# A change to a kernel

A Trainium2 kernel in raw Bass. Each change is traced through the code before it is run; then its result is given, and at the end why.

## The inputs

From the reference program:

~~~python
kernel_name = 'mk_adaln_ffn_d2_seqx_r8_b57a33'
~~~

The reference program's inputs, by name, type and shape:

~~~text
x: float32 [128, 32, 512]
cond_128: float32 [128, 128]
fside_S_0: float32 [32]
L0_cond_weight: float32 [32, 8, 9]
L0_cond_c_weight: float32 [32, 128]
L0_ffn_W_gate: float32 [512, 8]
L0_ffn_b_gate: float32 [8]
L0_ffn_W_e: float32 [8, 512, 512]
L0_ffn_b_e: float32 [8, 512]
L1_cond_W0: float32 [128, 128]
L1_cond_b0: float32 [128]
L1_cond_W1: float32 [128, 128]
L1_cond_b1: float32 [128]
L1_cond_W2: float32 [128, 8]
L1_cond_b2: float32 [8]
L1_cond_weight: float32 [8, 32, 32, 1]
L1_cond_bias_k: float32 [8, 32]
L1_ffn_qweight: int32 [64, 512]
L1_ffn_scales: float32 [512, 1]
L1_ffn_zeros: float32 [512, 1]
L1_ffn_bias: float32 [512]
~~~

## The kernel

This version passes the check below. Parts that the changes do not touch are left out, as marked.

~~~python
from contextlib import ExitStack
import numpy as np
import concourse.bass as bass
from concourse import mybir
F32 = mybir.dt.float32
BF16 = mybir.dt.bfloat16
F32R = mybir.dt.float32r
I32 = mybir.dt.int32
U32 = mybir.dt.uint32
ALU = mybir.AluOpType
ACT = mybir.ActivationFunctionType
AX = mybir.AxisListType
P = 128
N, C, L = 128, 32, 512
SUB = P // C
NG = N // SUB
TAPS, PAD, CG = 9, 4, 8
PH = L // P
B = 32
MH = P // B
SHIFTS = 3
KW = TAPS + 2 * (PH - 1)
E = 8
REGION = P + N * C
NT = (2 * N * C - E) // P + E
SURE = 2 * N * C // P
U = 4
XR = 4
FR = 8
DEPTH = 3
DR = 8
LK = L + 2
NO_PAIR = 1 << 20
EARLY = 8
AHEAD = 4
PRIMED = 4
BLOCKS = N * C // P
RS = B + 2
RK = 2 * B + 6
def live(i, n):
    return not isinstance(i, int) or 0 <= i < n
def wait(eng, sem, value):
    if not isinstance(value, int) or value > 0:
        eng.wait_ge(sem, value)
def stepped(eng, step, first, lo, hi, last):
    assert (hi - lo) % U == 0 and lo % U == 0
    for i in range(first, lo):
        step(i, i % U)
    with eng.Fori(0, (hi - lo) // U) as k:
        base = k * U + lo
        for j in range(U):
            step(base + j, j)
    for i in range(hi, last):
        step(i, i % U)
def unrolled(step, first, last):
    for i in range(first, last):
        step(i, i % U)
def ring_count(i, j, ring):
    return (i - j % ring) * (16 // ring) + 16
def build_program(nc, x, cond, fside, conv_w, ctx_w, w_gate, b_gate, w_e, b_e,
                  w0, b0, w1, b1, w2, b2, mix_w, mix_b, qweight, scales, zeros, bias, out):
    ctx = ExitStack()
    with ctx:
        def sb(name, shape, dt=F32):
            return ctx.enter_context(nc.sbuf_tensor(name, shape, dt))
        def sem(name):
            return ctx.enter_context(nc.semaphore(name))
        def dram(name, shape):
            return nc.dram_tensor(name, shape, F32, kind="Internal").ap()
# ... lines 70 to 80 left out
        token_rows = rows_r[0:RK, :]
        mix_bd = sb("mix_bd", [P, NG, P])
        wq = sb("wq", [P, 4, L], F32R)
        scale_bc = sb("scale_bc", [P, L])
        zero_bc = sb("zero_bc", [P, L])
        bias_bc = sb("bias_bc", [P, L])
        xt = sb("xt", [P, XR, L])
        x_quad = [xt[i * C:(i + 1) * C, :, :] for i in range(XR)]
        ring_a = sb("ring_a", [P, 2, L])
        phases = sb("phases", [P, 2, SUB, P + 2])
        lT = sb("lT", [P, AHEAD, L])
        hT = lT[:, 2:4, :]
        token_list = sb("token_list", [P, U, LK])
        htok = token_list[:, :, 0:L]
        ring_b = sb("ring_b", [P, U, L])
        orow_list = sb("orow_list", [P, 2, LK])
        orow = orow_list[:, :, 0:L]
        ident = sb("ident", [P, P])
        before = sb("before", [P, P], BF16)
        ones = sb("ones", [P, P], BF16)
        wconv = sb("wconv", [P, SHIFTS, PH, C])
        wg = sb("wg", [P, PH, E + P])
        bg_bc = sb("bg_bc", [P, E])
        iota_e = sb("iota_e", [P, E])
        region = sb("region", [P, E])
# ... lines 106 to 199 left out
        bank = [ctx.enter_context(nc.psum_tensor(f"bank{i}", [P, 512], F32)) for i in range(4)]
        ps_both = ctx.enter_context(nc.psum_tensor("bank45", [P, 2, 512], F32))
        bank += [ps_both[:, 0, :], ps_both[:, 1, :]]
        bank += [ctx.enter_context(nc.psum_tensor(f"bank{i}", [P, 512], F32)) for i in (6, 7)]
# ... lines 204 to 209 left out
        pads_ready = sem("pads_ready")
        consts = sem("consts")
        mixbd_zero = sem("mixbd_zero")
# ... lines 213 to 219 left out
        gate_ident = sem("gate_ident")
# ... lines 221 to 225 left out
        we_in = sem("we_in")
        x_in = [sem(f"x_in{i}") for i in range(XR)]
        dve_taps = sem("dve_taps")
        act_taps = sem("act_taps")
        wT_done = sem("wT_done")
        wconv_ready = sem("wconv_ready")
        condT_done = sem("condT_done")
        condT_ready = sem("condT_ready")
        ctx_mm = sem("ctx_mm")
        gate_sum = sem("gate_sum")
        ctx_ready = sem("ctx_ready")
        gbias_ready = sem("gbias_ready")
        deq = sem("deq")
        act_split = sem("act_split")
        dve_split = sem("dve_split")
        conv_done = sem("conv_done")
        hT_ready = sem("hT_ready")
        tok_done = sem("tok_done")
        tok_ready = sem("tok_ready")
        logit_ready = sem("logit_ready")
        top_ready = sem("top_ready")
        topi_ready = sem("topi_ready")
        expert_ready = sem("expert_ready")
        chosen1_ready = sem("chosen1_ready")
        chosen_ready = sem("chosen_ready")
# ... lines 251 to 267 left out
        lT_ready = sem("lT_ready")
# ... lines 269 to 292 left out
        N_CONSTS = 16
        WARM_START = 8
        N_RANK = 10
        N_NIBBLES = N_RANK + 3 + 2 + 4 * 2
        N_DEQ = N_NIBBLES + 3 + 3 + 3
        zeros_t = orow_list[:, 0, :]
        lo1, hi1 = U, NG // 2
        mlp_first = NG - 2 * U
        snap = hi1
        counted = snap - 1
        N_EARLY = 19
        lo2, hi2 = 2 * U, NT // U * U - 2 * U
        block = ctx.enter_context(nc.Block())
        def filled_by(g):
            return EARLY + E * (g + 2)
        def y_of(g):
            return htok[:, g, :] if g < PRIMED else y_t[:, g % U, :]
        def pick_taps(copy, phases_of, taps_ready):
            for t in range(SHIFTS):
                for p in phases_of:
                    k0 = PH * t - p + PH - 1
                    ins = copy(wsel[:, t * PH + p, :, :], wfull[:, :, k0:k0 + PH].rearrange("o i q -> o q i"))
                ins.then_inc(taps_ready, 1)
        def split_phase(copy, q, jq, jb):
            return copy(phases[q * C:(q + 1) * C, jb, :, 1:P + 1],
                        x_quad[jq].rearrange("c s (l q) -> c q s l", q=PH)[:, q, :, :])
        @block.sync
        def _(sp):
            sp.dma_start(x_quad[0], x_sub[0]).then_inc(x_in[0], 16)
            sp.wait_ge(wfull_zero, 1)
            for s in range(2):
                rows = slice(s * CG, (s + 1) * CG)
                sp.dma_start(wfull[rows, rows, PH - 1:PH - 1 + TAPS], conv_w[rows]).then_inc(convw_in, 16)
            sp.dma_start(cond_sb[:, :], cond).then_inc(cond_in, 16)
            sp.dma_start(cw_sb[:, :], ctx_w).then_inc(cond_in, 16)
            for g in range(1, XR):
                sp.dma_start(x_quad[g], x_sub[g]).then_inc(x_in[g], 16)
            for s in range(SUB):
                sp.dma_start(fs_col[s * C:(s + 1) * C, :], fside.rearrange("(c a) -> c a", a=1)).then_inc(fs_in, 16)
            def load_we(e):
                return sp.dma_start(we[:, bass.ds(e, 1), :, :].rearrange("m a p n -> m (a p n)"),
                                    w_e[bass.ds(e, 1)].rearrange("a (m p) n -> m (a p n)", p=PH)).then_inc(we_in, 16)
            def zero_head(e):
                return sp.dma_start(lists_d[bass.ds(e * REGION, P), :], zeros_t).then_inc(head_out, 16)
            sp.wait_ge(consts, N_CONSTS)
            load_we(0)
            zero_head(0)
            with sp.Fori(0, NG // XR - 1) as k:
                for j in range(XR):
                    sp.wait_ge(act_split, k * XR + j + 1)
                    sp.wait_ge(dve_split, k * XR + j + 1)
                    sp.dma_start(x_quad[j], x_sub[bass.ds(k * XR + XR + j, 1)].rearrange("a c s l -> c (a s) l")).then_inc(x_in[j], 16)
                load_we(k + 1)
                zero_head(k + 1)
            sp.wait_ge(early, N_EARLY)
            for j, s in enumerate(scattered):
                sp.wait_ge(s, 32 * len(range(j, counted, U)))
            row_reg = sp.alloc_register("row_reg")
            def list_step(s, j):
                a = s + U
                if live(a, NT):
                    ja = j
                    if isinstance(a, int) and a == EARLY:
                        sp.wait_ge(head_out, 16 * E)
                        for i, scat in enumerate(scattered):
                            sp.wait_ge(scat, 32 * len(range(i, NG, U)))
                        sp.wait_ge(tab_ready, 2)
                    if isinstance(a, int) and a < EARLY:
                        sp.reg_load(row_reg, tab_early[0:1, 0, a:a + 1])
                    else:
                        sp.reg_load(row_reg, tab[0:1, bass.ds(a - EARLY, 1)])
                    row = sp.snap(row_reg, min_val=0, max_val=E * REGION - P)
                    if isinstance(a, int) and a < XR:
                        sp.wait_ge(act_split, NG)
                        sp.wait_ge(dve_split, NG)
                    else:
                        wait(sp, lT_ready, a - XR + 1)
                        wait(sp, pair_ready, a - XR + 1)
                    for mh in range(MH):
                        sp.dma_start(xt[mh * B:(mh + 1) * B, ja, :].rearrange("r (h n) -> r h n", h=MH),
                                     lists_d[bass.ds(row, P), mh * P:(mh + 1) * P].rearrange("(h r) n -> r h n", r=B)
                                     ).then_inc(list_in[ja], 16)
                    sp.dma_start(keys[:, ja, :], lists_d[bass.ds(row, P), L:LK]).then_inc(list_in[ja], 16)
            for s in range(-U, 20):
                list_step(s, s % U)
                if s >= 16:
                    g = s - 16
                    sp.dma_start(htok[:, g, :], x_g[g]).then_inc(x3_in[g % XR], 16)
            stepped(sp, list_step, 20, 20, hi2 - U, NT - U)
            def load_x(a):
                sp.dma_start(xt[:, a % XR, :], x_g[a]).then_inc(x3_in[a % XR], 16)
            def load_pairs(a):
                sp.dma_start(found[:, a % FR, :, :], pairs_g[a]).then_inc(pairs_in[a % FR], 16)
            sp.wait_ge(lT_ready, NT)
            load_x(PRIMED)
            sp.wait_ge(exp_done, NT)
            for g in range(PRIMED, PRIMED + DEPTH):
                for i, done in enumerate(result_out):
                    sp.wait_ge(done, 16 * len(range(i, min(filled_by(g), NT), U)))
                load_pairs(g)
                if g + 1 < PRIMED + DEPTH:
                    load_x(g + 1)
            def row_step(g, j):
                sp.wait_ge(out_ready, g + 1)
                sp.dma_start(out_g[g], orow[:, j % 2, :]).then_inc(out_out[j % 2], 16)
                a = g + PRIMED + DEPTH
                if a < NG:
                    wait(sp, ya_ready, a - XR + 1)
                    load_x(a)
                    wait(sp, y_ready, a - FR + 1)
                    load_pairs(a)
# ... lines 404 to 407 left out
        def _(pool):
# ... lines 409 to 413 left out
            for edge in (0, P + 1):
                pool.memset(phases[:, :, :, edge:edge + 1], 0.0).then_inc(pads_ready, 1)
            for p in range(PH):
                pool.tensor_copy(wg[:, p, E:], ident[:, :]).then_inc(gate_ident, 1)
            pool.memset(before[:, :], 1.0).then_inc(consts, 1)
            pool.wait_ge(consts, 1)
            pool.dma_start(wg[:, :, 0:E], w_gate.rearrange("(m p) e -> m p e", p=PH)).then_inc(gate_in, 16)
            pool.affine_select(out=before[:, :], in_=before[:, :], compare_op=ALU.is_ge, fill=0.0, base=-1,
                               pattern=[[1, P]], channel_multiplier=-1).then_inc(consts, 1)
            pool.memset(ones[:, :], 1.0).then_inc(consts, 1)
            exact = dict(allow_small_or_imprecise_dtypes=True)
            pool.iota(iota_e[:, :], pattern=[[1, E]], base=0, channel_multiplier=0, **exact).then_inc(consts, 1)
            pool.iota(region[:, :], pattern=[[REGION, E]], base=P, channel_multiplier=0, **exact).then_inc(consts, 1)
            pool.iota(base[:, :], pattern=[[REGION, E]], base=P, channel_multiplier=0, **exact).then_inc(consts, 1)
            pool.iota(lane[:, :], pattern=[[0, 1]], base=0, channel_multiplier=1, **exact).then_inc(consts, 1)
            pool.iota(lane_i[:, :], pattern=[[0, 1]], base=0, channel_multiplier=1).then_inc(consts, 1)
            pool.memset(zero_row[:, :], 0.0).then_inc(consts, 1)
            pool.memset(prefix[:, :, :], 0.0).then_inc(consts, 1)
            pool.iota(slot_e[:, :, :], pattern=[[1, EARLY], [0, E]], base=0, channel_multiplier=0, **exact).then_inc(consts, 1)
            pool.memset(one_row[:, :], 1.0).then_inc(consts, 1)
            pool.iota(block_i, pattern=[[1, BLOCKS], [0, E]], base=1, channel_multiplier=0, **exact).then_inc(consts, 1)
            pool.memset(orow_list[:, 0, 0:L], 0.0).then_inc(consts, 1)
            pool.memset(orow_list[:, 0, L:LK], float(NO_PAIR)).then_inc(consts, 1)
            pool.iota(expert_of[:, :, 0:1], pattern=[[2 * P, NG], [0, 1]], base=0, channel_multiplier=2, **exact).then_inc(consts, 1)
            for dst, src in ((w0_sb[:, :], w0), (w1_sb[:, :], w1), (w2_sb[:, :], w2),
                             (b0_sb[:, :], b0.rearrange("(n a) -> n a", a=1)),
                             (b1_sb[:, :], b1.rearrange("(n a) -> n a", a=1)),
                             (b2_bc[:, :], b2.rearrange("(a e) -> a e", a=1).to_broadcast((P, E))),
                             (mixw_sb, mix_w.rearrange("k o i a -> k (o i a)")),
                             (mixb_w[:, :], mix_b)):
                pool.dma_start(dst, src).then_inc(mlp_in, 16)
            pool.memset(mix_bd[:, :, :], 0.0).then_inc(mixbd_zero, 1)
            def scatter_step(g, j):
                wait(pool, tok_ready, g + 1)
                wait(pool, key_ready, g + 1)
                wait(pool, rowi_ready, g + 1)
                pool.sem_inc(scatter_go, 1)
                for k in range(2):
                    pool.indirect_dma_start(lists_d, bass.IndirectOffsetOnAxis(ap=row_i[:, j, k:k + 1], axis=0),
                                            token_list[:, j, :], None, bounds_check=E * REGION - 1,
                                            oob_is_err=False).then_inc(scattered[j], 16)
            stepped(pool, scatter_step, 0, lo1, hi1, NG)
            pool.memset(token_rows.bitcast(F32), 1.0).then_inc(mixb_one, 1)
            for s in range(NT):
                pool.wait_ge(result_ready, s + 1)
                pool.wait_ge(pair_ready, s + 1)
                if s == EARLY:
                    for i, done in enumerate(result_out):
                        pool.wait_ge(done, 16 * len(range(i, EARLY, U)))
                pool.sem_inc(scatter2_go, 1)
                pool.indirect_dma_start(pairs_d, bass.IndirectOffsetOnAxis(ap=pair_i[:, s % DR:s % DR + 1], axis=0),
                                        ring_b[:, s % U, :], None, bounds_check=2 * N * C - 1,
                                        oob_is_err=False).then_inc(result_out[s % U], 16)
                for g in range(PRIMED):
                    if s == filled_by(g) + 2:
                        pool.wait_ge(deq, N_DEQ)
                        for i, done in enumerate(result_out):
                            pool.wait_ge(done, 16 * len(range(i, filled_by(g), U)))
                        wait(pool, y_ready, g - 1)
                        pool.dma_start(pairs_first[:, g % 2, :, :], pairs_g[g]).then_inc(first_in[g], 16)
        @block.scalar
        def _(act):
            act.wait_ge(wfull_zero, 1)
            for s in range(2, C // CG):
                rows = slice(s * CG, (s + 1) * CG)
                act.dma_start(wfull[rows, rows, PH - 1:PH - 1 + TAPS], conv_w[rows]).then_inc(convw_in, 16)
            act.dma_start(bg_bc[:, :], b_gate.rearrange("(a e) -> a e", a=1).to_broadcast((P, E))).then_inc(bg_in, 16)
            act.wait_ge(ident_ready, 2)
            act.copy(g0[:, 0:1], ident[:, 0:1])
            act.wait_ge(convw_in, 16 * (C // CG))
            pick_taps(act.copy, range(PH // 2, PH), act_taps)
            def step1(g, j):
                if live(g, NG):
                    wait(act, conv_done, g + 1)
                    wait(act, tok_done, g - 1)
                    act.copy(hT[:, j % 2, :].rearrange("m (p s o) -> m s p o", p=PH, s=SUB),
                             ps_conv[j % 2][:, :].rearrange("m (s p o) -> m s p o", s=SUB, p=PH)).then_inc(hT_ready, 1)
                a = g + 2
                if live(a, NG):
                    ja = (j + 2) % U
                    wait(act, x_in[ja], ring_count(a, ja, XR))
                    wait(act, conv_done, a - 1)
                    for q in range(PH // 2, PH):
                        ins = split_phase(act.copy, q, ja, j % 2)
                    ins.then_inc(act_split, 1)
                b = g - 2
                if live(b, NG):
                    jb = (j - 2) % U
                    wait(act, expert_ready, b + 1)
                    act.copy(token_list[:, jb, L:LK],
                             expert_of[:, bass.ds(b, 1), 0:2].rearrange("p a k -> p (a k)")).then_inc(key_ready, 1)
                a = g - 1
                if live(a, NG):
                    ja = (j - 1) % U
                    wait(act, partial_ready, a + 1)
                    wait(act, scattered[ja], (a - ja) * (32 // U))
                    if isinstance(g, int) and a == 0:
                        act.wait_ge(ctx_ready, SUB)
                    rows = htok[:, ja, :].rearrange("t (h b q l) -> t b q h l", h=MH, b=2, q=2)
                    for b in range(2):
                        ins = act.activation(rows[:, b, :, :, :],
                                             ps_both[:, b, 0:2 * (E + P)].rearrange("t (q n) -> t q n", q=2)[:, :, E:].rearrange("t q (h l) -> t q h l", h=MH),
                                             ACT.Identity, bias=ctx_col[:, bass.ds(a, 1)])
                    ins.then_inc(tok_ready, 1)
                if isinstance(g, int) and hi1 + 2 <= g < hi1 + 6:
                    e = slice((g - hi1 - 2) * 2, (g - hi1 - 2) * 2 + 2)
                    act.dma_start(be_bc[:, e, :].rearrange("p e n -> p (e n)"),
                                  b_e[e].rearrange("(a e) n -> a (e n)", a=1).to_broadcast((P, 2 * L))).then_inc(be_in, 16)
                if isinstance(g, int) and g >= mlp_first:
# ... lines 523 to 529 left out
                    if g == mlp_first + 3:
                        act.wait_ge(mlp_ev, 5)
                        act.activation(att_x[:, :], att[:, :], ACT.Exp, accum_out=att_s[:, 0:1]).then_inc(mlp_ev, 1)
            act.wait_ge(pads_ready, 2)
            stepped(act, step1, -2, lo1, hi1, NG + 2)
            act.wait_ge(mlp_mm, 7)
            def step2(s, j):
                a = s
                if live(a, NT):
                    wait(act, sum_ready, a + 1)
                    wait(act, result_out[j], (a - j) * (16 // U))
                    act.activation(ring_b[:, j, :], ring_a[:, j % 2, :], ACT.Relu, scale=0.5).then_inc(result_ready, 1)
            def store_mix():
                act.wait_ge(mlp_ev, 11)
                act.wait_ge(mixb_split, 3)
                act.dma_start(mixb_d[0], mixb_hi[:, :].bitcast(F32)).then_inc(mix_out, 16)
                act.dma_start(mixb_d[1], mixb_lo[:, :].bitcast(F32)).then_inc(mix_out, 16)
                act.dma_start(mix_d, mix_sb[:, :, :]).then_inc(mix_out, 16)
            def load_mix_bias():
                act.wait_ge(mix_out, 48)
                act.wait_ge(mixb_one, 1)
                for half in range(2):
                    pair = 2 * B + 2 * half
                    act.dma_start(token_rows[pair:pair + 2, :].bitcast(F32),
                                  mixb_d[half:half + 1].rearrange("a n c -> a (n c)").to_broadcast((2, N * C))).then_inc(mix_in, 16)
            def load_mix(s):
                act.wait_ge(mixbd_zero, 1)
                rows = slice(s * C, (s + 1) * C)
                act.dma_start(mix_bd[rows, :, rows],
                              mix_d.rearrange("(g s) i o -> s i g o", s=SUB)[s]).then_inc(mix_in, 16)
            for s in range(lo2):
                step2(s, s % U)
                act.dma_start(words[s:P:8, :, :], qweight.rearrange("(q w) n -> w q n", q=PH)).then_inc(q_in, 16)
                if s == 1:
                    act.dma_start(scale_bc[:, :], scales.rearrange("n a -> a n").to_broadcast((P, L))).then_inc(q_in, 16)
                if s == 3:
# ... lines 566 to 576 left out
            def step3(g, j):
                if live(g, NG):
                    wait(act, terms_done, g + 1)
                    act.copy(token_rows[0:RS, g * P:(g + 1) * P], ps_terms[j % 2][0:RS, 0:P]).then_inc(thigh_ready, 1)
                a = g + 1
                if live(a, NG):
                    ja = (j + 1) % 2
                    wait(act, mixed_done, a + 1)
                    wait(act, lin_done, a - 1)
                    act.copy(high[:, ja, :], ps_mix[ja][:, :]).then_inc(high_ready, 1)
            stepped(act, step2, 28, 28, hi2, hi2)
            for s in range(hi2, NT):
                step2(s, s % U)
                if s == 60:
                    step3(-1, U - 1)
                if s == 63:
                    step3(0, 0)
            unrolled(step3, 1, NG)
        @block.vector
        def _(dve):
            def split_x(a, ja):
                wait(dve, x_in[ja], ring_count(a, ja, XR))
                wait(dve, conv_done, a - 1)
                for q in range(PH // 2):
                    ins = split_phase(dve.tensor_copy, q, ja, ja % 2)
                ins.then_inc(dve_split, 1)
            dve.memset(wfull[:, :, :], 0.0).then_inc(wfull_zero, 1)
            dve.wait_ge(convw_in, 16 * (C // CG))
            pick_taps(dve.tensor_copy, range(PH // 2), dve_taps)
            split_x(0, 0)
            for t in range(SHIFTS):
                dve.wait_ge(wT_done, t + 1)
                dve.tensor_copy(wconv[:, t, :, :].rearrange("k p o -> k (p o)"), ps_w[t][:, 0:P]).then_inc(wconv_ready, 1)
            dve.wait_ge(condT_done, 2)
            dve.tensor_copy(condT[:, :], ps_misc[:, 0:N]).then_inc(condT_ready, 1)
            dve.tensor_copy(cwT[:, :, :], ps_misc[:, N:N + C].rearrange("k (a c) -> k a c", a=1).to_broadcast((P, SUB, C))).then_inc(condT_ready, 1)
            deqs = [0]
            def deq_step(ins):
                deqs[0] += 1
                ins.then_inc(deq, 1)
                dve.wait_ge(deq, deqs[0])
            def odd_even():
                deq_step(dve.tensor_scalar(odd_i[:, :], lane_i[:, :], 1, None, ALU.bitwise_and))
                deq_step(dve.tensor_copy(odd[:, :], odd_i[:, :]))
                deq_step(dve.tensor_scalar(even[:, :], odd[:, :], -1.0, 1.0, ALU.mult, ALU.add))
            def nibble_shifts():
                dve.wait_ge(q_in, 16 * (8 + 3))
                deq_step(dve.tensor_scalar(nib_shift[:, :], lane_i[:, :], 7, None, ALU.bitwise_and))
                deq_step(dve.tensor_scalar(nib_shift[:, :], nib_shift[:, :], 2, None, ALU.logical_shift_left))
            def nibbles(first):
                nibble = orow[:, 1, :].bitcast(I32)
                for q in (first, first + 1):
                    deq_step(dve.tensor_scalar(nibble, words[:, q, :], nib_shift[:, 0:1], 15, ALU.logical_shift_right, ALU.bitwise_and))
                    deq_step(dve.tensor_copy(wq[:, q, :], nibble))
            def rank_masks():
                deq_step(dve.tensor_scalar(ones_r[:, :], zero_row[:, :], 1.0, None, ALU.add))
                deq_step(dve.tensor_scalar(cls_i[:, :], lane_i[:, :], 1, None, ALU.logical_shift_right))
                deq_step(dve.tensor_copy(cls_p[:, :], cls_i[:, :]))
                deq_step(dve.tensor_scalar(term[:, 3:4], cls_p[:, :], 0.0, -1.0, ALU.is_equal, ALU.mult))
                deq_step(dve.tensor_scalar(term[:, 0:1], cls_p[:, :], float(B // 2), -1.0, ALU.is_equal, ALU.mult))
                deq_step(dve.tensor_tensor(term[:, 0:1], term[:, 0:1], term[:, 3:4], ALU.add))
                deq_step(dve.tensor_scalar(term[:, 1:2], cls_p[:, :], float(B), None, ALU.is_equal))
                deq_step(dve.tensor_scalar(term[:, 3:4], cls_p[:, :], float(B + 1), None, ALU.is_equal))
                deq_step(dve.tensor_tensor(term[:, 1:2], term[:, 1:2], term[:, 3:4], ALU.add))
                deq_step(dve.tensor_scalar(term[:, 2:3], cls_p[:, :], float(B + 2), None, ALU.is_equal))
# ... lines 642 to 644 left out
            def rank_sums():
                dve.wait_ge(colsum_done, 1)
                deq_step(dve.tensor_tensor(full, ps_low[0][0:RK, :], scale_bc[0:RK, :], ALU.mult))
                deq_step(dve.scalar_tensor_tensor(full, zero_bc[0:RK, :], float(-L), full, ALU.mult, ALU.add))
                deq_step(dve.tensor_scalar(full, full, term[0:RK, 1:2], None, ALU.mult))
            def rank_rows():
                deq_step(dve.scalar_tensor_tensor(full, zero_bc[0:RK, :], term[0:RK, 0:1], full, ALU.mult, ALU.add))
                deq_step(dve.scalar_tensor_tensor(full, bias_bc[0:RK, :], term[0:RK, 2:3], full, ALU.mult, ALU.add))
                deq_step(dve.tensor_copy(full_high.bitcast(F32R), full))
            def rank_split():
                deq_step(dve.tensor_tensor(full_low, full, full_high, ALU.subtract))
                deq_step(dve.tensor_scalar(full, full_high, even[0:RK, 0:1], None, ALU.mult))
                deq_step(dve.scalar_tensor_tensor(terms_w[:, :], full_low, odd[0:RK, 0:1], full, ALU.mult, ALU.add))
            split_x(1, 1)
            dve.wait_ge(consts, N_CONSTS)
            def context_columns():
                dve.wait_ge(ctx_mm, 1)
                dve.wait_ge(fs_in, 16 * SUB)
                for s in range(SUB):
                    rows = slice(s * C, (s + 1) * C)
                    dve.tensor_scalar(ctx_col[rows, :], ps_misc[rows, 0:N].rearrange("p (g s) -> p s g", s=SUB)[:, s, :],
                                      fs_col[rows, 0:1], None, ALU.add).then_inc(ctx_ready, 1)
                dve.wait_ge(gate_sum, 1)
                dve.wait_ge(ctx_ready, SUB)
                dve.tensor_tensor(gate_bias[:, :, :], ctx_col[:, :].rearrange("p (g a) -> p g a", a=1).to_broadcast((P, NG, E)),
                                  bank[0][:, 0:E].rearrange("p (a e) -> p a e", a=1).to_broadcast((P, NG, E)), ALU.mult).then_inc(gbias_ready, 1)
                dve.wait_ge(gbias_ready, 1)
                dve.wait_ge(bg_in, 16)
                dve.tensor_tensor(gate_bias[:, :, :], gate_bias[:, :, :],
                                  bg_bc[:, :].rearrange("p (a e) -> p a e", a=1).to_broadcast((P, NG, E)), ALU.add).then_inc(gbias_ready, 1)
# ... lines 675 to 690 left out
            def step1(g, j):
# ... lines 692 to 695 left out
                if live(g, NG):
                    wait(dve, conv_done, g + 1)
                if isinstance(g, int) and g == 0:
                    context_columns()
# ... lines 700 to 733 left out
                if live(a, NG):
                    wait(dve, topi_ready, a + 1)
                    dve.tensor_scalar(expert_of[:, bass.ds(a, 1), 1:3].rearrange("p a k -> p (a k)"), topi[:, 0:2], 0.0, None, ALU.add).then_inc(expert_ready, 1)
                    wait(dve, expert_ready, a + 1)
                    e1, e2 = (expert_of[:, bass.ds(a, 1), 1 + k:2 + k].rearrange("p a k -> p (a k)") for k in range(2))
                    dve.tensor_scalar(chosen1[:, :], iota_e[:, :], e1, None, ALU.is_equal).then_inc(chosen1_ready, 1)
                    wait(dve, chosen1_ready, a + 1)
                    wait(dve, rank_done, a - 3)
                    dve.scalar_tensor_tensor(chosen[:, ja, :], iota_e[:, :], e2, chosen1[:, :], ALU.is_equal, ALU.add).then_inc(chosen_ready, 1)
            n_early = [0]
            def early_op(*stage):
                for ins in stage:
                    ins.then_inc(early, 1)
                n_early[0] += len(stage)
            def early_wait():
                dve.wait_ge(early, n_early[0])
            def early_table(step):
                if step == 0:
                    dve.wait_ge(base_ready, counted)
# ... lines 753 to 790 left out
                             dve.tensor_scalar(slot_expert[:, 0:EARLY], early_sum[:, 1, :], -1.0, None, ALU.add))
            def step1_late(g, j):
                step1(g, j)
                if snap <= g <= snap + 10:
                    early_table(g - snap)
            def transpose_list(a, ja):
                wait(dve, list_in[ja], (a - ja) * (80 // XR) + 80)
                wait(dve, exp_done, a - AHEAD + 1)
                dve.transpose(lT[:, ja, :].rearrange("m (p h r) -> m h p r", p=PH, h=MH),
                              xt[:, ja, :].rearrange("r (h p l) -> r h p l", h=MH, p=PH)).then_inc(lT_ready, 1)
                wait(dve, result_out[ja], 16 * ((a - DR - ja) // U + 1))
                dve.scalar_tensor_tensor(pair_i[:, a % DR:a % DR + 1], keys[:, ja, 1:2], slot_expert[:, a:a + 1],
                                         keys[:, ja, 0:1], ALU.not_equal, ALU.add).then_inc(pair_ready, 1)
            def add_bias(s, j):
                if isinstance(s, int) and s < EARLY:
                    expert = dve.value_load(tab_early[0:1, 1, s:s + 1], min_val=0, max_val=E - 1)
                else:
                    expert = dve.value_load(tab[1:2, bass.ds(s - EARLY, 1)], min_val=0, max_val=E - 1)
                wait(dve, exp_done, s + 1)
                wait(dve, result_ready, s - 1)
                dve.tensor_tensor(ring_a[:, j % 2, :], ps_exp[j % 2][:, :],
                                  be_bc[:, bass.ds(expert, 1), :].rearrange("p a n -> p (a n)"), ALU.add).then_inc(sum_ready, 1)
            stepped(dve, step1, 0, lo1, hi1, hi1)
            for g in range(hi1, NG - 2):
                step1_late(g, g % U)
            assert n_early[0] == N_EARLY
# ... lines 817 to 831 left out
            def then(*stage):
                for ins in stage:
                    ins.then_inc(table, 1)
                n[0] += len(stage)
                dve.wait_ge(table, n[0])
# ... lines 837 to 865 left out
            def copy_mix(k):
                dve.wait_ge(mlp_mm, 5 + k)
                src = ps_kernels[k][:, :].rearrange("n (o i) -> n i o", i=C)
                dve.tensor_copy(mix_sb[:, :, k * 16:k * 16 + 16], src).then_inc(mlp_ev, 1)
            def split_mix_bias():
                dve.wait_ge(mlp_mm, 7)
                dve.tensor_copy(mixb_sb[:, :], ps_misc[:, 0:C]).then_inc(mixb_split, 1)
                dve.tensor_copy(mixb_hi[:, :], ps_misc[:, 0:C]).then_inc(mixb_split, 1)
                dve.wait_ge(mixb_split, 2)
                dve.tensor_tensor(mixb_lo[:, :], mixb_sb[:, :], mixb_hi[:, :].bitcast(F32), ALU.subtract).then_inc(mixb_split, 1)
# ... lines 876 to 883 left out
            def step2(s, j):
                if live(s + AHEAD - 2, NT):
                    transpose_list(s + AHEAD - 2, (j + AHEAD - 2) % U)
                if isinstance(s, int) and s in side_work:
                    side_work[s]()
                if live(s, NT):
                    add_bias(s, j)
            def step3(g, j):
# ... lines 892 to 897 left out
                if PRIMED <= a < NG:
                    wait(dve, x3_in[ja], ring_count(a, ja, XR))
                    wait(dve, pairs_in[a % FR], (a - PRIMED) // FR * 16 + 16)
                    wait(dve, out_ready, a - 3)
                    dve.tensor_tensor(y_t[:, ja, :], xt[:, ja, :], found[:, a % FR, 0, :], ALU.add).then_inc(ya_ready, 1)
                if live(c, NG):
                    wait(dve, lin_done, c + 1)
# ... lines 905 to 919 left out
            def first_y(g):
                def add_pairs():
                    dve.wait_ge(x3_in[g % XR], 16)
                    dve.wait_ge(first_in[g], 16)
                    dve.tensor_tensor(htok[:, g, :], htok[:, g, :], pairs_first[:, g % 2, 0, :], ALU.add).then_inc(ya_ready, 1)
                    dve.wait_ge(ya_ready, g + 1)
                    dve.scalar_tensor_tensor(htok[:, g, :], htok[:, g, :], 1.0, pairs_first[:, g % 2, 1, :], ALU.mult, ALU.add,
                                             accum_out=ysum[:, g:g + 1]).then_inc(y_ready, 1)
                return add_pairs
            def first_low():
                dve.wait_ge(mix_in, 16 * (2 + SUB))
                step3(-1, U - 1)
            side_work = {6: split_mix_bias, 9: rank_masks, 10: odd_even, 11: nibble_shifts, 12: lambda: nibbles(0), 13: lambda: nibbles(2),
                         17: rank_sums, 18: rank_rows, 19: rank_split, 61: first_low, 64: lambda: step3(0, 0)}
            for g in range(PRIMED):
                side_work[filled_by(g) + 5] = first_y(g)
            unrolled(step2, 6, NT)
            assert deqs[0] == N_DEQ
            unrolled(step3, 1, NG + 2)
        @block.tensor
        def _(pe):
            def warm_up(times):
                for _ in range(times):
                    pe.transpose(bank[0][:, 0:P], ident[:, :], ident[:, :])
            pe.wait_ge(ident_ready, 2)
            warm_up(WARM_START)
            pe.wait_ge(cond_in, 32)
            pe.transpose(ps_misc[:, 0:N], cond_sb[:, :], ident[:, :]).then_inc(condT_done, 1)
            pe.transpose(ps_misc[:, N:N + C], cw_sb[:, :], ident[0:C, 0:C]).then_inc(condT_done, 1)
            for t in range(SHIFTS):
                pe.wait_ge(dve_taps, t + 1)
                pe.wait_ge(act_taps, t + 1)
                for p in range(PH):
                    mm = pe.transpose(ps_w[t][:, p * C:(p + 1) * C],
                                      wsel[:, t * PH + p, :, :].rearrange("o q i -> o (q i)"), ident[0:C, 0:C])
                mm.then_inc(wT_done, 1)
            def context_products():
                pe.wait_ge(condT_ready, 2)
                pe.matmul(ps_misc[:, 0:N], cwT[:, :, :].rearrange("k s c -> k (s c)"), condT[:, :], start=True, stop=True).then_inc(ctx_mm, 1)
                pe.wait_ge(gate_in, 16)
                pe.wait_ge(consts, N_CONSTS)
                for p in range(PH):
                    mm = pe.matmul(bank[0][:, 0:E], one_row[:, 0:1].to_broadcast((P, P)), wg[:, p, 0:E],
                                   start=(p == 0), stop=(p == PH - 1))
                mm.then_inc(gate_sum, 1)
            def mix_layers(step):
                if step == 0:
                    pe.wait_ge(mlp_in, 16 * 8)
                    pe.matmul(ps_misc[:, 0:N], w0_sb[:, :], condT[:, :], start=True, stop=True).then_inc(mlp_mm, 1)
                if step == 1:
                    pe.wait_ge(mlp_ev, 1)
                    pe.matmul(ps_misc[:, 0:N], w1_sb[:, :], g0[:, :], start=True, stop=True).then_inc(mlp_mm, 1)
                if step == 2:
                    pe.wait_ge(mlp_ev, 2)
                    pe.matmul(ps_misc[:, 0:E], g1[:, :], w2_sb[:, :], start=True, stop=True).then_inc(mlp_mm, 1)
                if step == 4:
                    pe.wait_ge(mlp_ev, 8)
                    pe.transpose(ps_misc[0:E, 0:N], att_n[:, :], ident[:, :]).then_inc(mlp_mm, 1)
                if step == NG + 1 - mlp_first:
                    pe.wait_ge(mlp_ev, 9)
                    for k in range(2):
                        pe.matmul(ps_kernels[k][:, :], attT[:, :], mixw_sb[:, k * 512:(k + 1) * 512], start=True, stop=True).then_inc(mlp_mm, 1)
                    pe.matmul(ps_misc[:, 0:C], attT[:, :], mixb_w[:, :], start=True, stop=True).then_inc(mlp_mm, 1)
            def count_ranks(a, ja):
                wait(pe, chosen_ready, a + 1)
                wait(pe, base_ready, a)
                pe.matmul(ps_rank[:, 0:E], before[:, :], chosen[:, ja, :], start=True, stop=True)
                pe.matmul(ps_rank[:, E:2 * E], ones[:, :], chosen[:, ja, :], start=True, stop=True).then_inc(rank_done, 1)
            def gate_and_rows(a, ja):
                wait(pe, hT_ready, a + 1)
                wait(pe, partial_ready, a)
                wait(pe, tok_ready, a)
                if isinstance(a, int) and a == 0:
                    pe.wait_ge(gate_in, 16)
                    pe.wait_ge(gate_ident, PH)
                    pe.wait_ge(consts, N_CONSTS)
                for p in range(PH):
                    cols = slice(p % 2 * (E + P), (p % 2 + 1) * (E + P))
                    mm = pe.matmul(ps_both[:, p // 2, cols], hT[:, ja % 2, p * P:(p + 1) * P], wg[:, p, :], start=True, stop=True)
                mm.then_inc(tok_done, 1)
            def step1(g, j):
                if live(g, NG):
                    wait(pe, act_split, g + 1)
                    wait(pe, dve_split, g + 1)
                    wait(pe, hT_ready, g - 1)
                    if isinstance(g, int) and g == 0:
                        pe.wait_ge(wconv_ready, SHIFTS)
                    for s in range(SUB):
                        for t in range(SHIFTS):
                            mm = pe.matmul(ps_conv[j % 2][:, s * P:(s + 1) * P], phases[:, j % 2, s, t:t + P],
                                           wconv[:, t, :, :].rearrange("k p o -> k (p o)"),
                                           start=(t == 0), stop=(t == SHIFTS - 1))
                    mm.then_inc(conv_done, 1)
                if isinstance(g, int) and g == 0:
                    context_products()
                for_rank = (count_ranks, g - 2, (j - 2) % U)
                for_gate = (gate_and_rows, g - 1, (j - 1) % U)
                last = isinstance(g, int) and g == NG
                for part, a, ja in (for_gate, for_rank) if last else (for_rank, for_gate):
                    if live(a, NG):
                        part(a, ja)
# ... lines 1021 to 1023 left out
            def product(s, j):
                if isinstance(s, int) and s < EARLY:
                    expert = pe.value_load(tab_early[0:1, 1, s:s + 1], min_val=0, max_val=E - 1)
                else:
                    expert = pe.value_load(tab[1:2, bass.ds(s - EARLY, 1)], min_val=0, max_val=E - 1)
                wait(pe, lT_ready, s + 1)
                wait(pe, sum_ready, s - 1)
                for p in range(PH):
                    mm = pe.matmul(ps_exp[j % 2][:, :], lT[:, j, p * P:(p + 1) * P],
                                   we[:, bass.ds(expert, 1), p, :].rearrange("m a n -> m (a n)"),
                                   start=(p == 0), stop=(p == PH - 1))
                mm.then_inc(exp_done, 1)
            def step2(s, j):
                if isinstance(s, int) and s >= SURE:
# ... lines 1038 to 1040 left out
                    with pe.Else():
                        pe.wait_ge(exp_done, s)
                        pe.wait_ge(lT_ready, s + 1)
                        pe.sem_inc(exp_done, 1)
                else:
                    product(s, j)
                if isinstance(s, int) and s == 15:
                    pe.wait_ge(deq, N_NIBBLES)
                    for q in range(PH):
                        mm = pe.matmul(ps_low[0][0:RK, :], ones_r[:, :], wq[:, q, :], start=(q == 0), stop=(q == 3))
                    mm.then_inc(colsum_done, 1)
            gate_and_rows(NG - 1, (NG - 1) % U)
            pe.wait_ge(early, N_EARLY)
            pe.wait_ge(we_in, 16 * E)
            product(0, 0)
            count_ranks(NG - 2, (NG - 2) % U)
            product(1, 1)
            count_ranks(NG - 1, (NG - 1) % U)
            mix_layers(NG + 1 - mlp_first)
            for s in range(2, 5):
                product(s, s % U)
            pe.wait_ge(tab_ready, 1)
            pe.transpose(ps_misc[0:3, 256:256 + P], tab_f[:, :], ident[:, :]).then_inc(tab_done, 1)
            pe.matmul(ps_misc[:, 256 + P:256 + 2 * P], tab_f[:, 1:2].to_broadcast((P, P)), ident[:, :], start=True, stop=True).then_inc(tab_done, 1)
            for s in range(5, EARLY):
                product(s, s % U)
            pe.wait_ge(tab_ready, 2)
            def mix_group(a):
                wait(pe, y_ready, a + 1)
                wait(pe, low_ready, a - 1)
                for q in range(4):
                    mm = pe.matmul(ps_mix[a % 2][:, q * P:(q + 1) * P], y_of(a)[:, q * P:(q + 1) * P],
                                   mix_bd[:, a, :], start=True, stop=True)
                mm.then_inc(mixed_done, 1)
            def sum_terms(a):
                wait(pe, tlow_ready, a - 1)
                pe.matmul(ps_terms[a % 2][0:RS, 0:P], ysum[:, a % FR:a % FR + 1].to_broadcast((P, RS)),
                          mix_bd[:, a, :], start=True, stop=True).then_inc(terms_done, 1)
            def step3(g, j):
                a = g + 1
# ... lines 1081 to 1115 left out
_INS = ['x', 'cond_128', 'fside_S_0', 'L0_cond_weight', 'L0_cond_c_weight', 'L0_ffn_W_gate', 'L0_ffn_b_gate',
# ... lines 1117 to 1119 left out
def kernel(**inputs):
# ... lines 1121 to 1124 left out
    for name in _INS:
        a = np.ascontiguousarray(inputs[name])
        arrays[f"in_{name}"] = a
        args.append(nc.dram_tensor(f"in_{name}", a.shape, mybir.dt.from_np(a.dtype), kind="ExternalInput").ap())
    result = nc.dram_tensor("out", (N, C, L), F32, kind="ExternalOutput").ap()
# ... lines 1130 to 1133 left out
~~~

## The check

Each version is built for the chip and then run in the instruction-level simulator with its race detector on. The run must end, and the outputs must be finite and agree with the reference within bounds. A version can fail by a data race, a semaphore race, a deadlock, NaN or inf, wrong values, a read of memory that it has not written, or a refusal by the build. The simulator fills memory that was never written with NaN and refuses most reads of bytes that still belong to an earlier tile. The race detector takes semaphore waits and drains, with what follows from them, as order. Queue order serves between TensorE's matmuls and transposes, except in the row-tile case below; on another engine it does not order a compute instruction's write after an earlier compute instruction's read, whatever the distance. It also counts as data races, when nothing orders them, two engines on one PSUM bank and 32-partition quadrant, reads included; two matmuls from different row tiles of one tiling mode into one bank and quadrant; and two Pool instructions in which different Q7 cores both read or both write the same 16 partitions, the cores being counted from each operand's start partition. A wait on an engine's compute instruction covers its earlier compute instructions. Most reads of SBUF or PSUM bytes last written under another tensor's name are refused, padding included.

## Change 1, to the kernel above

~~~diff
--- before.py
+++ after.py
@@ -93,6 +93,7 @@
         token_list = sb("token_list", [P, U, LK])
         htok = token_list[:, :, 0:L]
         ring_b = sb("ring_b", [P, U, L])
+        first_list = [ring_a[:, 0, :], ring_a[:, 1, :], ring_b[:, 2, :], ring_b[:, 3, :]]
         orow_list = sb("orow_list", [P, 2, LK])
         orow = orow_list[:, :, 0:L]
         ident = sb("ident", [P, P])
@@ -238,6 +239,7 @@
         deq = sem("deq")
         act_split = sem("act_split")
         dve_split = sem("dve_split")
+        pool_split = sem("pool_split")
         conv_done = sem("conv_done")
         hT_ready = sem("hT_ready")
         tok_done = sem("tok_done")
@@ -313,6 +315,8 @@
                     k0 = PH * t - p + PH - 1
                     ins = copy(wsel[:, t * PH + p, :, :], wfull[:, :, k0:k0 + PH].rearrange("o i q -> o q i"))
                 ins.then_inc(taps_ready, 1)
+        def list_of(a, ja):
+            return first_list[a] if isinstance(a, int) and a < len(first_list) else xt[:, ja, :]
         def split_phase(copy, q, jq, jb):
             return copy(phases[q * C:(q + 1) * C, jb, :, 1:P + 1],
                         x_quad[jq].rearrange("c s (l q) -> c q s l", q=PH)[:, q, :, :])
@@ -341,6 +345,7 @@
                 for j in range(XR):
                     sp.wait_ge(act_split, k * XR + j + 1)
                     sp.wait_ge(dve_split, k * XR + j + 1)
+                    sp.wait_ge(pool_split, k * XR + j + 1)
                     sp.dma_start(x_quad[j], x_sub[bass.ds(k * XR + XR + j, 1)].rearrange("a c s l -> c (a s) l")).then_inc(x_in[j], 16)
                 load_we(k + 1)
                 zero_head(k + 1)
@@ -362,14 +367,15 @@
                     else:
                         sp.reg_load(row_reg, tab[0:1, bass.ds(a - EARLY, 1)])
                     row = sp.snap(row_reg, min_val=0, max_val=E * REGION - P)
-                    if isinstance(a, int) and a < XR:
+                    if isinstance(a, int) and a == XR:
                         sp.wait_ge(act_split, NG)
                         sp.wait_ge(dve_split, NG)
-                    else:
+                        sp.wait_ge(pool_split, NG)
+                    if not isinstance(a, int) or a >= XR:
                         wait(sp, lT_ready, a - XR + 1)
                         wait(sp, pair_ready, a - XR + 1)
                     for mh in range(MH):
-                        sp.dma_start(xt[mh * B:(mh + 1) * B, ja, :].rearrange("r (h n) -> r h n", h=MH),
+                        sp.dma_start(list_of(a, ja)[mh * B:(mh + 1) * B, :].rearrange("r (h n) -> r h n", h=MH),
                                      lists_d[bass.ds(row, P), mh * P:(mh + 1) * P].rearrange("(h r) n -> r h n", r=B)
                                      ).then_inc(list_in[ja], 16)
                     sp.dma_start(keys[:, ja, :], lists_d[bass.ds(row, P), L:LK]).then_inc(list_in[ja], 16)
@@ -435,6 +441,16 @@
             pool.memset(orow_list[:, 0, 0:L], 0.0).then_inc(consts, 1)
             pool.memset(orow_list[:, 0, L:LK], float(NO_PAIR)).then_inc(consts, 1)
             pool.iota(expert_of[:, :, 0:1], pattern=[[2 * P, NG], [0, 1]], base=0, channel_multiplier=2, **exact).then_inc(consts, 1)
+            def split_x(a, ja):
+                wait(pool, x_in[ja], ring_count(a, ja, XR))
+                wait(pool, conv_done, a - 1)
+                wait(pool, pool_split, a)
+                split_phase(pool.tensor_copy, 3, ja, ja % 2).then_inc(pool_split, 1)
+            pool.wait_ge(consts, N_CONSTS)
+            pool.wait_ge(pads_ready, 2)
+            pool.wait_ge(gate_ident, PH)
+            split_x(0, 0)
+            split_x(1, 1)
             for dst, src in ((w0_sb[:, :], w0), (w1_sb[:, :], w1), (w2_sb[:, :], w2),
                              (b0_sb[:, :], b0.rearrange("(n a) -> n a", a=1)),
                              (b1_sb[:, :], b1.rearrange("(n a) -> n a", a=1)),
@@ -442,8 +458,11 @@
                              (mixw_sb, mix_w.rearrange("k o i a -> k (o i a)")),
                              (mixb_w[:, :], mix_b)):
                 pool.dma_start(dst, src).then_inc(mlp_in, 16)
-            pool.memset(mix_bd[:, :, :], 0.0).then_inc(mixbd_zero, 1)
+            split_x(2, 2)
+            split_x(3, 3)
             def scatter_step(g, j):
+                if live(g + U, NG):
+                    split_x(g + U, j)
                 wait(pool, tok_ready, g + 1)
                 wait(pool, key_ready, g + 1)
                 wait(pool, rowi_ready, g + 1)
@@ -452,7 +471,7 @@
                     pool.indirect_dma_start(lists_d, bass.IndirectOffsetOnAxis(ap=row_i[:, j, k:k + 1], axis=0),
                                             token_list[:, j, :], None, bounds_check=E * REGION - 1,
                                             oob_is_err=False).then_inc(scattered[j], 16)
-            stepped(pool, scatter_step, 0, lo1, hi1, NG)
+            unrolled(scatter_step, 0, NG)
             pool.memset(token_rows.bitcast(F32), 1.0).then_inc(mixb_one, 1)
             for s in range(NT):
                 pool.wait_ge(result_ready, s + 1)
@@ -464,6 +483,10 @@
                 pool.indirect_dma_start(pairs_d, bass.IndirectOffsetOnAxis(ap=pair_i[:, s % DR:s % DR + 1], axis=0),
                                         ring_b[:, s % U, :], None, bounds_check=2 * N * C - 1,
                                         oob_is_err=False).then_inc(result_out[s % U], 16)
+                if s < E:
+                    pool.wait_ge(pool_split, NG)
+                    groups = slice(s * NG // E, (s + 1) * NG // E)
+                    pool.memset(mix_bd[:, groups, :], 0.0).then_inc(mixbd_zero, 1)
                 for g in range(PRIMED):
                     if s == filled_by(g) + 2:
                         pool.wait_ge(deq, N_DEQ)
@@ -493,9 +516,7 @@
                     ja = (j + 2) % U
                     wait(act, x_in[ja], ring_count(a, ja, XR))
                     wait(act, conv_done, a - 1)
-                    for q in range(PH // 2, PH):
-                        ins = split_phase(act.copy, q, ja, j % 2)
-                    ins.then_inc(act_split, 1)
+                    split_phase(act.copy, 2, ja, j % 2).then_inc(act_split, 1)
                 b = g - 2
                 if live(b, NG):
                     jb = (j - 2) % U
@@ -553,7 +574,7 @@
                     act.dma_start(token_rows[pair:pair + 2, :].bitcast(F32),
                                   mixb_d[half:half + 1].rearrange("a n c -> a (n c)").to_broadcast((2, N * C))).then_inc(mix_in, 16)
             def load_mix(s):
-                act.wait_ge(mixbd_zero, 1)
+                act.wait_ge(mixbd_zero, E)
                 rows = slice(s * C, (s + 1) * C)
                 act.dma_start(mix_bd[rows, :, rows],
                               mix_d.rearrange("(g s) i o -> s i g o", s=SUB)[s]).then_inc(mix_in, 16)
@@ -797,7 +818,7 @@
                 wait(dve, list_in[ja], (a - ja) * (80 // XR) + 80)
                 wait(dve, exp_done, a - AHEAD + 1)
                 dve.transpose(lT[:, ja, :].rearrange("m (p h r) -> m h p r", p=PH, h=MH),
-                              xt[:, ja, :].rearrange("r (h p l) -> r h p l", h=MH, p=PH)).then_inc(lT_ready, 1)
+                              list_of(a, ja).rearrange("r (h p l) -> r h p l", h=MH, p=PH)).then_inc(lT_ready, 1)
                 wait(dve, result_out[ja], 16 * ((a - DR - ja) // U + 1))
                 dve.scalar_tensor_tensor(pair_i[:, a % DR:a % DR + 1], keys[:, ja, 1:2], slot_expert[:, a:a + 1],
                                          keys[:, ja, 0:1], ALU.not_equal, ALU.add).then_inc(pair_ready, 1)
@@ -946,6 +967,7 @@
             pe.wait_ge(cond_in, 32)
             pe.transpose(ps_misc[:, 0:N], cond_sb[:, :], ident[:, :]).then_inc(condT_done, 1)
             pe.transpose(ps_misc[:, N:N + C], cw_sb[:, :], ident[0:C, 0:C]).then_inc(condT_done, 1)
+            warm_up(WARM_START // 2)
             for t in range(SHIFTS):
                 pe.wait_ge(dve_taps, t + 1)
                 pe.wait_ge(act_taps, t + 1)
@@ -953,6 +975,7 @@
                     mm = pe.transpose(ps_w[t][:, p * C:(p + 1) * C],
                                       wsel[:, t * PH + p, :, :].rearrange("o q i -> o (q i)"), ident[0:C, 0:C])
                 mm.then_inc(wT_done, 1)
+            warm_up(WARM_START)
             def context_products():
                 pe.wait_ge(condT_ready, 2)
                 pe.matmul(ps_misc[:, 0:N], cwT[:, :, :].rearrange("k s c -> k (s c)"), condT[:, :], start=True, stop=True).then_inc(ctx_mm, 1)
@@ -1001,6 +1024,7 @@
                 if live(g, NG):
                     wait(pe, act_split, g + 1)
                     wait(pe, dve_split, g + 1)
+                    wait(pe, pool_split, g + 1)
                     wait(pe, hT_ready, g - 1)
                     if isinstance(g, int) and g == 0:
                         pe.wait_ge(wconv_ready, SHIFTS)
@@ -1049,6 +1073,7 @@
                     for q in range(PH):
                         mm = pe.matmul(ps_low[0][0:RK, :], ones_r[:, :], wq[:, q, :], start=(q == 0), stop=(q == 3))
                     mm.then_inc(colsum_done, 1)
+            mix_layers(NG + 1 - mlp_first)
             gate_and_rows(NG - 1, (NG - 1) % U)
             pe.wait_ge(early, N_EARLY)
             pe.wait_ge(we_in, 16 * E)
@@ -1056,7 +1081,6 @@
             count_ranks(NG - 2, (NG - 2) % U)
             product(1, 1)
             count_ranks(NG - 1, (NG - 1) % U)
-            mix_layers(NG + 1 - mlp_first)
             for s in range(2, 5):
                 product(s, s % U)
             pe.wait_ge(tab_ready, 1)
~~~

### Trace

1. Hunks in order.
- `first_list`: lists 0–3 land in `ring_a` slots 0, 1 and `ring_b` slots 2, 3.
- New semaphore `pool_split`; `list_of` picks `first_list[a]` for a < 4, else `xt[:, ja, :]`.
- SP reload loop also waits `pool_split`.
- `list_step`: split waits move from a < 4 to a == 4; destination is `list_of`.
- Pool `split_x` (phase 3) for a = 0..3 up front, a = g+4 in `scatter_step`; the whole `mix_bd` memset is removed; the scatter loop is unrolled.
- Pool result loop: eight `mix_bd` memsets of 4 groups each; `load_mix` waits `mixbd_zero >= E`.
- ACT splits phase 2 only.
- `transpose_list` reads `list_of`.
- PE: two extra `warm_up` calls on `bank[0]`, a `pool_split` wait in `step1`, last `mix_layers` moved ahead of `gate_and_rows(31)`.

2. Pool copy operands. `split_phase(pool.tensor_copy, 3, ja, ja % 2)` writes `phases[96:128]` and reads `x_quad[ja]`, which is `xt` partitions 32·ja..32·ja+31. Both are SBUF fp32, 32 partitions, so no PSUM is involved. Coverage: DVE phases 0, 1; ACT phase 2; Pool phase 3; all four are written. ACT slot `j % 2` equals a % 2 for a = g+2, matching Pool's `ja % 2`. `ring_count(a, ja, 4)` gives 16 for a = 0, 32 for a = 5, 128 for a = 31, one load each of 8 per quad.

3. Pool against Pool. The Trainium skill, "GPSIMD Engine Reference", states that consecutive Pool instructions are no barrier between Q7 cores. Before `split_x(0, 0)`: waits on `consts >= 16`, `pads_ready >= 2`, `gate_ident >= 4` cover every earlier Pool instruction. Between splits: `wait(pool, pool_split, a)`. Between them sit only Pool-issued DMAs. After the last split: `token_rows` memset follows `scatter_step(31)`, which waits `tok_ready >= 32`; that follows `conv_done` 32, which follows `pool_split >= 32`. The `mix_bd` memsets wait `pool_split >= NG` and cover all 128 partitions from partition 0, the same core per partition, on disjoint groups 4s..4s+3. Memset s = 0 against the `token_rows` memset: both start at partition 0 (`rows_r[0:RK, :]`), so the cores match.

4. Reuse of `phases` and `xt`. Pool split a overwrites slot a % 2 after `conv_done >= a-1`, the end of conv a−2, its last reader. PE conv g waits `pool_split >= g+1`. SP reloads quad j with group a+4 after all three splits reach a+1. All three edges are printed.

5. Deadlock from the Pool order? Pool runs split 0..3, then per g: split(g+4), scatter g. split(g+4) needs conv g+2. PE `step1(g+2)` needs `pool_split >= g+3` (given), and comes after `step1(g+1)`, whose parts are `count_ranks(g-1)` and `gate_and_rows(g)`; the latter waits `tok_ready >= g`. Token row g−1 waits `scattered` for scatter g−5, issued earlier. `hT_ready >= g+1` needs conv g and `tok_done >= g-1`. None needs scatter g. g = 0: split 2 needs conv 0, which needs `wconv_ready`, `pads_ready` and the splits of group 0. split 3 needs conv 1, after `context_products`, whose `gate_in` DMA Pool issued earlier. x load g+4 needs splits of g only. Last: g = 27 splits 31. The `mlp_in` DMAs go out before split 2. No cycle in the printed waits.

6. Early lists: who used `ring_a`/`ring_b` before SP writes them? `counted` = 15. SP has passed the reload loop (splits ≥ 28), `early >= 19` and scatters 0..14. Lists 0–3 now carry no split wait, and no longer touch `xt`. Printed users of `ring_a`: `add_bias` and ACT `step2`; of `ring_b`: ACT `step2` and the result scatter, all in the expert phase. Aliases of these rings could be declared in lines 106–199, and DVE `step1` is partly left out; those lines are not judged. The DMA writes and the transpose reads use the same tensor names, ordered by `list_in[ja] >= 80` (four data DMAs plus keys).

7. Overwrite of the early lists.
- `ring_a` slot 0: `add_bias(0)` waits `exp_done >= 1`; `product(0)` waits `lT_ready >= 1`, the transpose of list 0. Ordered through PE.
- slot 1: `add_bias(1)`, `exp_done >= 2`, `lT_ready >= 2`. Likewise.
- `ring_b` slot 2: ACT `step2(2)` waits `sum_ready >= 3`, from `add_bias(2)`, `exp_done >= 3`, `lT_ready >= 3`.
- slot 3: the same chain with 4.
ACT `step2(0)`, `step2(1)` write `ring_b` slots 0, 1, which hold no list. The chains close each write-after-read.

8. List 4 into `xt` slot 0: at a == 4 SP waits all three splits ≥ 32, then `lT_ready >= 1`, `pair_ready >= 1`. Lists 5–7 follow on the SP sequencer after those waits. List 8 overwrites list 4 after `lT_ready >= 5`. `keys` for a < 4 lost only split waits, which concern `xt`. In `stepped` (a ≥ 24 or symbolic) `list_of` returns `xt`.

9. `mix_bd` zeroing now happens in s = 0..7 of the result loop. Its readers `mix_group`/`sum_terms` come far later, behind `mix_in`; `load_mix` waits for all 8. Can ACT block on it? Memset 7 follows `result_ready >= 8`, i.e. ACT `step2(7)`. ACT's loop is `range(lo2)` = 0..7 with `step2(s)` first; the call site of `load_mix` is in lines 566–576, left out. A call before `step2(7)` would hang; the printed lines do not place it there. Moving the memset late and adding `pool_split >= NG` fits `mix_bd` having no earlier reader.

10. Extra warm-ups write `bank[0][:, 0:P]`. The second follows the `condT` transposes, while DVE has not yet reached PSUM. The third follows the last `wT_done` increment, while DVE copies `ps_w[t][:, 0:P]` with nothing ordering the two. The Trainium skill, "PSUM — Partial Sum Buffer", makes two engines on one bank and quadrant an error. This matters only if `ps_w` includes `bank[0]`; the bank map is in lines 204–209, left out. Afterwards conv 0 waits `wconv_ready >= 3`, and the `gate_sum` matmul into `bank[0]` uses `start=True` at p = 0, in PE order, so the warm-up data is overwritten.

11. Moved `mix_layers(9)` (mlp_first = 24). It waits `mlp_ev >= 9` and writes `ps_kernels[0..1]` and `ps_misc[:, 0:C]`. `mlp_ev` comes from the MLP chain: ACT's part at g = 27, PE's step 4 at g = 28, both before `gate_and_rows(31)`; no printed link needs `tok_done` 32. `ps_misc`: its previous reader produced `attT`, behind `mlp_ev >= 9`. It loses the waits on `early`, `we_in`, `chosen_ready`, `base_ready`, `hT_ready >= 32`. If `ps_kernels` shared banks with `ps_conv` or `ps_both`, ACT's reads could overlap; the map is unseen. `copy_mix` reads wait `mlp_mm >= 5+k`, and `mlp_mm` keeps its increment order.

12. Weighing. No printed line shows a fault. Every new Pool, SP and ring access is closed by a printed wait. Three risks rest on omitted lines: the bank of `ps_w` against the third warm-up, the banks of `ps_kernels` against the earlier matmuls, and the position of `load_mix`. The first two would be data races, the third a hang. The riskiest visible access is `add_bias(0)` overwriting list 0 in `ring_a`, closed by `wait(dve, exp_done, s + 1)` through `wait(pe, lT_ready, s + 1)`. The forecast is a pass.

Verdict before the run: it passes the check (chance of passing: 62 in 100).

### Result

The version failed with a data race.

~~~text
RaceCondition: Serialization hazard (Pool instruction with Q7 core 2 reading SBUF partitions 32-47 then Pool instruction with Q7 core 0 reading SBUF partitions 32-47): the earlier instruction completes at semaphore $152 >= 32 and engine Pool has only waited for $152 >= 0 when the current instruction issues; two Q7 cores both reading, or both writing, the same 16 SBUF partitions at the same time can corrupt data and hang the Pool engine (seen on trn2 hardware). Make the Pool engine wait for the earlier instruction's completion before it issues the current one.
Earlier instruction:
I-1618 :  PL DMACopy out=[dt.float32@lists_d_set:[[514, 33792], [1, 514]]] in=[dt.float32@token_list_set:[[2056, 128], [1, 514]], dt.int32@row_i_set+1:[[8, 128], [1, 1]], R[Pool_val_33791_1616]] queue=qPoolDynamic mode=Copy oob_is_err=False cce_op=AluOpType.bypass single_packet=False ant_dge_precooked=False  update:S[scattered0]+=16
Current instruction:
I-1622 :  PL TensorCopy wait:S[pool_split]>=5 out=[dt.float32@phases_set+100361:[[1040, 32], [130, 4], [1, 128]]] in=[dt.float32@xt_set+65539:[[2048, 32], [4, 512]]]  update:S[pool_split]++1
~~~

## Trying a fix

The message pairs two Pool reads of partitions 32-47. `I-1618` is the second indirect DMA of scatter 0 (`row_i_set+1`), whose offsets in `row_i` span partitions 0-127, so core 2 has 32-47. `I-1622`, waiting `pool_split>=5`, is `split_x(5, 1)` in `scatter_step(1)`: it reads `x_quad[1]` from partition 32, so core 0 has them. The two DMAs of scatter 0 bring `scattered0` to 32, and Pool never waits for that. The call of `split_x(g + U, j)` inside `scatter_step` set this off; step 3 of the trace wrongly passed over the scatters between splits. The reverse order slips too: scatter 1 follows split 5 with no wait for `pool_split >= 6`. A repair that keeps this split between the scatters must supply both orders, by waits or explicit drains. Waiting around each interleaved split keeps phase 3 on Pool; earlier scatters are covered by the preceding steps' waits.

~~~diff
--- before.py
+++ after.py
@@ -463,5 +463,8 @@
             def scatter_step(g, j):
                 if live(g + U, NG):
+                    if g > 0:
+                        pool.wait_ge(scattered[(g - 1) % U], 32 * ((g - 1) // U + 1))
                     split_x(g + U, j)
+                    pool.wait_ge(pool_split, g + U + 1)
                 wait(pool, tok_ready, g + 1)
                 wait(pool, key_ready, g + 1)
~~~

Before split g+4, both DMAs of scatter g-1 have landed; before scatter g, that split has completed. The counts are exact: 32 per scatter of a slot and g+5 splits. The waits count only work that Pool has already issued, and Pool issues later increments after them, so no semaphore race or cycle is added. After g = 27 no split remains. Hidden faults may still show later: aliases of the rings, banks of the moved `mix_layers`, or the place of `load_mix`. A pass is likelier than not. Chance of passing: 74 in 100.

The patched version passed the check.

The run confirms that both waits around the interleaved splits satisfy the check; it was not run on a chip. The message names no operand: `row_i` as the one read is a likely reading, since `token_list` also spans 128 partitions. The patch cures the fault and keeps the split on Pool. It gives up overlap between split and scatter, also at g = 0, 4, ..., 24, whose split's cores match. No run tested either wait alone.

## Why change 1 failed

The rule comes from the check and the message: two Q7 cores must not both read, or both write, the same 16 partitions unordered, even in different tensors. A DMA issued from Pool counts when its operand is read on those cores. In the original kernel no Pool compute stood between the scatters of `scatter_step`, and all scatters start at partition 0, so the cores matched. The message reports harm seen on trn2.

The trace in hindsight. Step 3's "Between them sit only Pool-issued DMAs" is true, but it does not clear the splits, because from scatter 0 on those DMAs are the indirect ones. The step checked split against split and did not hold the scatters to the core rule. Step 2 had already noted that the copy reads "`xt` partitions 32·ja..32·ja+31", and the three waits in `split_x` include no `scattered`. Split 4 also precedes scatter 0, but reads from partition 0; split 5 is the first one issued after a scatter.

Step 12's "Every new Pool, SP and ring access is closed by a printed wait" is therefore false. So is its "No printed line shows a fault": `split_x` and `scatter_step` are both printed. Step 3's "cover every earlier Pool instruction" also passes over the `gate_in` DMA, which none of those three waits names; the check reports no fault there.

The patched version keeps the extra warm-ups, the moved `mix_layers` and the late zeroing of `mix_bd`, and it passes. The three risks that step 12 rested on omitted lines did not show in the check.

To carry over. When a Pool instruction is placed before or after another one, an indirect DMA issued from Pool included, count the Q7 cores from each operand's start partition. Where different cores both read, or both write, the same 16 partitions, look for a wait, direct or through other waits, or an explicit drain, that covers the earlier one's completion, in both orders.
